# A change to a kernel

A Trainium2 kernel in Tile for eight cores. Each change is traced through the code before it is run; then its result is given, and at the end why.

## The inputs

From the reference program:

~~~python
kernel_name = 'mk_macaron_d1_jaxref_r4_4f53df'
~~~

The reference program's inputs, by name, type and shape, before any split over the cores:

~~~text
L0_attn_x: bfloat16 [8, 2048, 256]
L0_attn_Uq: bfloat16 [8, 32, 32]
L0_attn_Vq: bfloat16 [8, 32, 32]
L0_attn_bq: bfloat16 [8, 32]
L0_attn_Uk: bfloat16 [8, 32, 32]
L0_attn_Vk: bfloat16 [8, 32, 32]
L0_attn_bk: bfloat16 [8, 32]
L0_attn_Uv: bfloat16 [8, 32, 32]
L0_attn_Vv: bfloat16 [8, 32, 32]
L0_attn_bv: bfloat16 [8, 32]
L0_ffn_w_router: bfloat16 [256]
L0_ffn_W_qkv: bfloat16 [768, 256]
L0_ffn_W_out: bfloat16 [256, 256]
L0_ffn_g1: bfloat16 [256]
L0_ffn_g2: bfloat16 [256]
L0_ffn_W1: bfloat16 [682, 256]
L0_ffn_W2: bfloat16 [682, 256]
L0_ffn_W3: bfloat16 [256, 682]
~~~

## The kernel

This version passes the check below.

~~~python
import numpy as np
import concourse.bass as bass
import concourse.tile as tile
from concourse import mybir
BF = mybir.dt.bfloat16
F16 = mybir.dt.float16
F32 = mybir.dt.float32
I32 = mybir.dt.int32
ACT = mybir.ActivationFunctionType
ALU = mybir.AluOpType
AX = mybir.AxisListType
P = 128
T = 2048
D = 256
NT = 16
NX = 270
ALLC = ("core_a", "core_b", "hbm")
def input_shard_spec():
    return {"L0_attn_x": (ALLC, None, None)}
def kernel(tc, ins, outs):
    Kern(tc, ins, outs).run()
class Kern:
    def __init__(self, tc, ins, outs):
        self.tc, self.nc = tc, tc.nc
        self.ins = {k[3:]: v for k, v in ins.items()}
        self.out = outs[0]
    SHARED = {"f_P16": "g0", "rv15": "g0", "f_Pb": "g1", "rvf": "g1", "ub": "g4", "f_u": "g4", "wqkv": "g5", "AmT": "g5", "tk_j1": "g6", "f_q0p": "g6", "tk_j2": "g7", "f_q1p": "g7", "xn": "g2", "hn2": "g2", "xnT": "g3", "base": "g3", "raw": "rv"}
    def st(self, shape, dt, name, bufs=None):
        return self.sb.tile(shape, dt, name=name, tag=self.SHARED.get(name, name), bufs=bufs or 1)
    def pm(self, shape, dt=F32, name="pm"):
        return self.psm.tile(shape, dt, name=name, tag="m")
    def psc(self, shape, dt=F32):
        return self.pss.tile(shape, dt, name="sc", tag="sc")
    def copy(self, dst, src, act):
        if act:
            self.nc.scalar.activation(dst, src, ACT.Copy)
        else:
            self.nc.vector.tensor_copy(out=dst, in_=src)
    def rsqrt(self, y, v, shape, tag, steps=3):
        nc = self.nc
        t = self.st(shape, F32, "rs_t" + tag, bufs=2)
        ti = self.st(shape, I32, "rs_i" + tag, bufs=2)
        nc.vector.tensor_scalar(out=ti[:], in0=v.bitcast(I32), scalar1=1, scalar2=None, op0=ALU.logical_shift_right)
        nc.vector.tensor_scalar(out=y.bitcast(I32), in0=ti[:], scalar1=-1.0, scalar2=float(0x5F3759DF), op0=ALU.mult, op1=ALU.add)
        for _ in range(steps):
            nc.vector.scalar_tensor_tensor(out=t[:], in0=y, scalar=-0.5, in1=y, op0=ALU.mult, op1=ALU.mult)
            nc.vector.tensor_tensor(out=t[:], in0=t[:], in1=v, op=ALU.mult)
            nc.vector.scalar_tensor_tensor(out=y, in0=t[:], scalar=1.5, in1=y, op0=ALU.add, op1=ALU.mult)
    def split3(self, dst, src, shape, tag, n=3):
        nc = self.nc
        r = self.st(shape, F32, "sp" + tag, bufs=2)
        cur = src
        for i in range(n):
            nc.vector.tensor_copy(out=dst(i), in_=cur)
            if i < n - 1:
                nc.vector.tensor_tensor(out=r[:], in0=cur, in1=dst(i), op=ALU.subtract)
                cur = r[:]
    def run(self):
        tc, nc = self.tc, self.nc
        with (
            tc.tile_pool(name="sb", bufs=1) as self.sb,
            tc.psum_pool(name="psm", bufs=2) as self.psm,
            tc.psum_pool(name="pss", bufs=2) as self.pss,
            tc.psum_pool(name="psa", bufs=2) as self.psa,
        ):
            self.load()
            self.stats1()
            self.stream()
            self.ffn2()
    def load(self):
        tc, nc, st, ins = self.tc, self.nc, self.st, self.ins
        x = ins["attn_x"][0].rearrange("(p t) d -> p t d", p=P)
        self.xe = xe = st([P, NT, NX], BF, "xe")
        for i in range(4):
            (nc.sync if i % 2 == 0 else nc.scalar).dma_start(out=xe[:, 4 * i : 4 * i + 4, 0:D], in_=x[:, 4 * i : 4 * i + 4, :])
        i128 = np.eye(P, dtype=np.float32)
        tri = np.triu(np.ones((P, P), np.float32), 1)
        row = np.broadcast_to(np.arange(1, P + 1, dtype=np.float32), (P, P))
        pc = np.arange(P, dtype=np.float32)[:, None]
        blk = (np.arange(P)[:, None] // 32 == np.arange(4)[None, :]).astype(np.float32)
        ids = np.stack([np.broadcast_to(pc, (P, NT)), np.broadcast_to(np.arange(NT, dtype=np.float32), (P, NT))], 2).reshape(P, 32)
        dl = -(np.arange(P)[:, None] % 32 == np.arange(4)[None, :]).astype(np.float32)
        tbl = np.concatenate([i128, tri, row, pc, pc + 1, blk, ids, dl], 1).astype(np.float32)
        W = tbl.shape[1]
        dr = nc.inline_tensor(np.ascontiguousarray(tbl), name="ctab")
        self.ct = ct = st([P, W], F32, "ct")
        nc.sync.dma_start(out=ct[:], in_=dr[:, :])
        self.idf = ct[:, 0:P]
        self.cp, self.cp1 = ct[:, 384:385], ct[:, 385:386]
        blk4 = ct[:, 386:390]
        self.dl = ct[:, 422:426]
        self.wb = wb = st([P, D], BF, "wb")
        nc.scalar.dma_start(out=wb[:], in_=ins["ffn_w_router"][:].partition_broadcast(P))
        uv = st([P, 6, 2, 32], BF, "uv")
        for i, n in enumerate(("Uq", "Vq", "Uk", "Vk", "Uv", "Vv")):
            (nc.sync, nc.scalar)[i % 2].dma_start(out=uv[:, i], in_=ins["attn_" + n][:, :, :].rearrange("(c j) o r -> (j o) c r", c=2))
        bqk_b = st([P, 4], BF, "bqk_b")
        nc.sync.dma_start(out=bqk_b[:, 0:2], in_=ins["attn_bq"][:, :].rearrange("(c j) o -> (j o) c", c=2))
        nc.scalar.dma_start(out=bqk_b[:, 2:4], in_=ins["attn_bk"][:, :].rearrange("(c j) o -> (j o) c", c=2))
        self.bvb = bvb = st([P, D], BF, "bvb")
        nc.sync.dma_start(out=bvb[:], in_=ins["attn_bv"][:, :].rearrange("h o -> (h o)").partition_broadcast(P))
        gb = st([P, 4], BF, "gb")
        nc.sync.dma_start(out=gb[:, 0:2], in_=ins["ffn_g1"][:].rearrange("(c p) -> p c", p=P))
        nc.scalar.dma_start(out=gb[:, 2:4], in_=ins["ffn_g2"][:].rearrange("(c p) -> p c", p=P))
        wqkv = st([P, 6, D], BF, "wqkv")
        nc.sync.dma_start(out=wqkv[:], in_=ins["ffn_W_qkv"][:, :].rearrange("(c p) d -> p c d", p=P))
        wout = st([P, 2, D], BF, "wout")
        nc.scalar.dma_start(out=wout[:], in_=ins["ffn_W_out"][:, :].rearrange("(c p) d -> p c d", p=P))
        raw = st([P, 4608], BF, "raw")
        w12 = raw[:, 0:3072].rearrange("p (i c d) -> p i c d", i=2, c=6)
        nc.gpsimd.memset(w12[:, :, 5, :], 0.0)
        for i, n in enumerate(("ffn_W1", "ffn_W2")):
            nc.sync.dma_start(out=w12[:, i, 0:5], in_=ins[n][0:640, :].rearrange("(c p) d -> p c d", p=P))
            nc.scalar.dma_start(out=w12[0:42, i, 5], in_=ins[n][640:682, :])
        w3 = raw[:, 3072:4608].rearrange("p (c d) -> p c d", c=2)
        nc.gpsimd.memset(w3[:, :, 682:768], 0.0)
        nc.sync.dma_start(out=w3[:, :, 0:682], in_=ins["ffn_W3"][:, :].rearrange("(c p) d -> p c d", p=P))
        self.idb = st([P, P], BF, "idb")
        nc.vector.tensor_copy(out=self.idb[:], in_=self.idf)
        self.trib = st([P, P], BF, "trib")
        nc.vector.tensor_copy(out=self.trib[:], in_=ct[:, 128:256])
        self.rowb = st([P, P], BF, "rowb")
        nc.vector.tensor_copy(out=self.rowb[:], in_=ct[:, 256:384])
        self.onesb = st([P, P], BF, "onesb")
        nc.vector.memset(self.onesb[:], 1.0)
        self.ones16 = st([P, 16], F32, "ones16")
        nc.vector.memset(self.ones16[:], 1.0)
        nc.vector.tensor_copy(out=xe[:, :, 268:270], in_=ct[:, 390:422].rearrange("p (t two) -> p t two", two=2))
        self.bqk = st([P, 4], F32, "bqk")
        nc.vector.tensor_copy(out=self.bqk[:], in_=bqk_b[:])
        self.g = st([P, 4], F32, "g")
        nc.vector.tensor_copy(out=self.g[:], in_=gb[:])
        junk = st([P, D], F32, "junk", bufs=2)
        self.rc = rc = st([P, 2], F32, "rc")
        nc.vector.scalar_tensor_tensor(out=junk[:], in0=wb[:], scalar=1.0, in1=wb[:], op0=ALU.mult, op1=ALU.mult, accum_out=rc[:, 0:1])
        nc.vector.tensor_reduce(out=rc[:, 1:2], in_=wb[:], axis=AX.X, op=ALU.add)
        wn = st([P, 1], F32, "wn")
        wr = st([P, 1], F32, "wr")
        nc.vector.tensor_scalar(out=wn[:], in0=rc[:, 0:1], scalar1=1e-12, scalar2=None, op0=ALU.add)
        self.rsqrt(wr[:], wn[:], [P, 1], "w")
        bnd = st([P, 1], F32, "bnd")
        nc.vector.scalar_tensor_tensor(out=bnd[:], in0=wn[:], scalar=16.02, in1=wr[:], op0=ALU.mult, op1=ALU.mult)
        self.tw = tw = st([P, 5], F32, "tw")
        self.td = td = st([P, 4], F32, "td")
        for i in range(5):
            nc.vector.tensor_scalar(out=tw[:, i : i + 1], in0=bnd[:], scalar1=2.0 / 128 ** (i + 1), scalar2=None, op0=ALU.mult)
        for i in range(4):
            nc.vector.scalar_tensor_tensor(out=td[:, i : i + 1], in0=self.cp, scalar=tw[:, i + 1 : i + 2], in1=tw[:, i : i + 1], op0=ALU.mult, op1=ALU.subtract)
        self.lo0 = st([P, 1], F32, "lo0")
        nc.vector.tensor_scalar(out=self.lo0[:], in0=bnd[:], scalar1=-1.0, scalar2=None, op0=ALU.mult)
        self.thr0 = st([P, 1], F32, "thr0")
        nc.vector.scalar_tensor_tensor(out=self.thr0[:], in0=self.cp, scalar=tw[:, 0:1], in1=self.lo0[:], op0=ALU.mult, op1=ALU.add)
        ub = st([P, 6, 2, 4, 32], BF, "ub")
        for i in range(6):
            nc.gpsimd.tensor_tensor(
                out=ub[:, i], in0=uv[:, i].unsqueeze(2).to_broadcast([P, 2, 4, 32]),
                in1=blk4.unsqueeze(1).unsqueeze(3).to_broadcast([P, 2, 4, 32]), op=ALU.mult)
        self.wat = st([P, 3, 2, P], F16, "wat")
        for i in range(3):
            pt = self.pm([P, 2, P], BF)
            for c in range(2):
                nc.tensor.transpose(pt[:, c], ub[:, 2 * i, c].rearrange("p j r -> p (j r)"), self.idb[:])
            ut = st([P, 2, P], BF, "ut", bufs=2)
            nc.vector.tensor_copy(out=ut[:], in_=pt[:])
            pw = self.pm([P, 2, P])
            for c in range(2):
                nc.tensor.matmul(pw[:, c], ub[:, 2 * i + 1, c].rearrange("p j r -> p (j r)"), ut[:, c], start=True, stop=True)
            nc.vector.tensor_copy(out=self.wat[:, i], in_=pw[:])
        self.wqk = st([P, 2, 2, 16, 32], BF, "wqk")
        nc.gpsimd.memset(self.wqk[:], 0.0)
        self.wv = st([P, 2, D], BF, "wv")
        self.wo = st([P, 2, D], BF, "wo")
        self.w12t = st([P, 2, 2, 768], BF, "w12t")
        self.w3t = st([P, 6, D], BF, "w3t")
        k = 0
        def ev(dst, src, mul=None):
            nonlocal k
            k += 1
            if k % 2:
                nc.scalar.activation(dst, src, ACT.Copy, scale=mul or 1.0)
            elif mul:
                nc.vector.tensor_scalar(out=dst, in0=src, scalar1=mul, scalar2=None, op0=ALU.mult)
            else:
                nc.vector.tensor_copy(out=dst, in_=src)
        def tr(dst_src):
            pt = self.pm([P, 8, P], BF)
            for j, (_, s) in enumerate(dst_src):
                nc.tensor.transpose(pt[:, j], s, self.idb[:])
            return pt
        def ffn_weights():
            for i in range(2):
                yield
                pt = tr([(0, wqkv[:, 2 * i + oc, ic * P : ic * P + P]) for ic in range(2) for oc in range(2)])
                for ic in range(2):
                    ev(self.wqk[:, i, ic, :, 0:16], pt[:, 2 * ic : 2 * ic + 2].rearrange("p a (h e) -> p (a h) e", e=16))
            pt = tr([(0, wqkv[:, 4 + oc, ic * P : ic * P + P]) for ic in range(2) for oc in range(2)]
                    + [(0, wout[:, oc, ic * P : ic * P + P]) for ic in range(2) for oc in range(2)])
            ev(self.wv[:], pt[:, 0:4].rearrange("p (a b) e -> p a (b e)", a=2))
            ev(self.wo[:], pt[:, 4:8].rearrange("p (a b) e -> p a (b e)", a=2))
            yield
            for i in range(2):
                for ic in range(2):
                    pt = tr([(0, w12[:, i, oc, ic * P : ic * P + P]) for oc in range(6)])
                    ev(self.w12t[:, i, ic], pt[:, 0:6].rearrange("p a e -> p (a e)"))
                    yield
            for half in range(2):
                pt = tr([(0, w3[:, oc, (3 * half + j) * P : (3 * half + j) * P + P]) for j in range(3) for oc in range(2)])
                ev(self.w3t[:, 3 * half : 3 * half + 3], pt[:, 0:6].rearrange("p (a b) e -> p a (b e)", b=2), mul=0.5)
                yield
        self.ffn_weights = ffn_weights
    def row_stats(self, x, tiles, act_tiles, mv, dot, tag):
        nc, st = self.nc, self.st
        s12 = st([P, NT, 2], F32, "s12" + tag)
        nx0 = st([P, NT], F32, "nx0" + tag)
        for t in act_tiles:
            nc.gpsimd.tensor_scalar(out=nx0[:, t : t + 1], in0=x(t)[:, 0:1], scalar1=-1.0, scalar2=None, op0=ALU.mult)
        for t in tiles:
            xr = x(t)
            if t in act_tiles:
                for i, f in enumerate((ACT.Identity, ACT.Square)):
                    ja = st([P, D], F32, "junka", bufs=2)
                    nc.scalar.activation(ja[:], xr, f, bias=nx0[:, t : t + 1], accum_out=s12[:, t, i : i + 1])
            else:
                bs = st([P, 6], F32, "bs", bufs=4)
                nc.vector.bn_stats(out=bs[:], in_=xr)
                nc.vector.bn_aggr(out=mv[:, t, :], in_=bs[:])
            junk = st([P, D], F32, "junk", bufs=2)
            nc.vector.scalar_tensor_tensor(out=junk[:], in0=xr, scalar=1.0, in1=self.wb[:], op0=ALU.mult, op1=ALU.mult, accum_out=dot[:, t : t + 1])
        if act_tiles:
            a0, a1 = act_tiles[0], act_tiles[-1] + 1
            step = act_tiles[1] - act_tiles[0]
            sl = slice(a0, a1, step)
            nc.vector.tensor_scalar(out=s12[:, sl, 0], in0=s12[:, sl, 0], scalar1=1.0 / D, scalar2=None, op0=ALU.mult)
            nc.vector.tensor_tensor(out=mv[:, sl, 0], in0=s12[:, sl, 0], in1=nx0[:, sl], op=ALU.subtract)
            nc.vector.tensor_tensor(out=mv[:, sl, 1], in0=s12[:, sl, 0], in1=s12[:, sl, 0], op=ALU.mult)
            nc.vector.scalar_tensor_tensor(out=mv[:, sl, 1], in0=s12[:, sl, 1], scalar=1.0 / D, in1=mv[:, sl, 1], op0=ALU.mult, op1=ALU.subtract)
    def ln_score(self, q4, mv, dot, n, tag):
        nc, st = self.nc, self.st
        ve = st([P, n], F32, "lf_ve" + tag, bufs=2)
        m, r, s = (q4[:, i, :] for i in (0, 1, 3))
        nc.vector.tensor_scalar(out=ve[:], in0=mv[:, :, 1], scalar1=1e-5, scalar2=None, op0=ALU.add)
        u = st([P, n], F32, "lf_u" + tag, bufs=2)
        nc.vector.scalar_tensor_tensor(out=u[:], in0=mv[:, :, 0], scalar=self.rc[:, 1:2], in1=dot[:], op0=ALU.mult, op1=ALU.subtract)
        self.rsqrt(r, ve[:], [P, n], tag)
        nc.vector.scalar_tensor_tensor(out=s, in0=u[:], scalar=-1.0, in1=r, op0=ALU.mult, op1=ALU.mult)
        nc.vector.tensor_copy(out=m, in_=mv[:, :, 0])
    def ln_rms(self, q4, mv, n, tag):
        nc, st = self.nc, self.st
        r, rh = q4[:, 1, :], q4[:, 2, :]
        u = st([P, n], F32, "lf_u" + tag, bufs=2)
        w = st([P, n], F32, "lf_w" + tag, bufs=2)
        nc.vector.tensor_tensor(out=w[:], in0=r, in1=r, op=ALU.mult)
        nc.vector.tensor_tensor(out=w[:], in0=w[:], in1=mv[:, :, 1], op=ALU.mult)
        nc.vector.tensor_scalar(out=w[:], in0=w[:], scalar1=1e-6, scalar2=None, op0=ALU.add)
        self.rsqrt(u[:], w[:], [P, n], tag)
        nc.vector.tensor_tensor(out=rh, in0=u[:], in1=r, op=ALU.mult)
    def stats1(self):
        nc, st = self.nc, self.st
        mv = st([P, NT, 2], F32, "mv")
        dot = st([P, NT], F32, "dot")
        self.row_stats(lambda t: self.xe[:, t, 0:D], range(NT), list(range(1, NT, 2)), mv, dot, "A")
        self.q4 = q4 = st([P, 4, NT], F32, "q4")
        self.ln_score(q4, mv, dot, NT, "A")
        a = st([P, NT], F32, "a1")
        v1 = st([P, NT], F32, "v1")
        c = st([P, NT], F32, "c1")
        nc.vector.tensor_scalar(out=a[:], in0=q4[:, 1, :], scalar1=0.5, scalar2=1.0, op0=ALU.mult, op1=ALU.add)
        nc.vector.tensor_tensor(out=v1[:], in0=a[:], in1=a[:], op=ALU.mult)
        nc.vector.tensor_tensor(out=v1[:], in0=v1[:], in1=mv[:, :, 1], op=ALU.mult)
        nc.vector.tensor_scalar(out=v1[:], in0=v1[:], scalar1=1e-5, scalar2=None, op0=ALU.add)
        self.rsqrt(c[:], v1[:], [P, NT], "A")
        nc.vector.tensor_tensor(out=c[:], in0=c[:], in1=a[:], op=ALU.mult)
        self.xn = xn = st([P, NT, D], F16, "xn")
        nmc = st([P, NT], F32, "nmc")
        nc.vector.scalar_tensor_tensor(out=nmc[:], in0=q4[:, 0, :], scalar=-1.0, in1=c[:], op0=ALU.mult, op1=ALU.mult)
        def norm(t):
            if t in (3, 4, 5, 6, 7):
                nc.scalar.activation(xn[:, t], self.xe[:, t, 0:D], ACT.Identity, scale=c[:, t : t + 1], bias=nmc[:, t : t + 1])
            else:
                e = nc.vector if t in (15, 0, 1, 2) else nc.gpsimd
                e.tensor_scalar(out=xn[:, t], in0=self.xe[:, t, 0:D], scalar1=q4[:, 0, t : t + 1], scalar2=c[:, t : t + 1], op0=ALU.subtract, op1=ALU.mult)
        self.norm = norm
        self.mv = mv
    def topk(self, s, background=None):
        nc, st = self.nc, self.st
        sa = [self.psc([P, 8, P]) for _ in range(2)]
        for t in range(NT):
            nc.tensor.matmul(sa[t // 8][:, t % 8], s[:, t : t + 1].to_broadcast([P, P]), self.idf, start=True, stop=True)
        if background:
            background()
        tw, td = self.tw, self.td
        lo, thr = self.lo0, self.thr0
        for it in range(4):
            j1 = st([P, 1024], BF, "tk_j1")
            j2 = st([P, 1024], BF, "tk_j2")
            c1 = st([P, 1], F32, "tk_c1", bufs=2)
            c2 = st([P, 1], F32, "tk_c2", bufs=2)
            nc.scalar.activation(j2[:], sa[1][:].rearrange("p a b -> p (a b)"), ACT.Sign, scale=-1.0, bias=thr[:], accum_out=c2[:])
            nc.vector.tensor_scalar(out=j1[:], in0=sa[0][:].rearrange("p a b -> p (a b)"), scalar1=thr[:], scalar2=None, op0=ALU.is_gt, op1=ALU.add, accum_out=c1[:])
            kc = st([P, 1], F32, "tk_kc", bufs=2)
            nc.vector.tensor_scalar(out=kc[:], in0=c1[:], scalar1=-1.0, scalar2=128.0 - 512.0, op0=ALU.mult, op1=ALU.add)
            ind = st([P, 1], BF, "tk_ind", bufs=2)
            nc.vector.scalar_tensor_tensor(out=ind[:], in0=c2[:], scalar=-0.5, in1=kc[:], op0=ALU.mult, op1=ALU.is_ge)
            pn = self.pm([P, 1])
            nc.tensor.matmul(pn[:], self.onesb[:], ind[:], start=True, stop=True)
            l1 = st([P, 1], F32, "tk_l1", bufs=2)
            nc.vector.scalar_tensor_tensor(out=l1[:], in0=tw[:, it : it + 1], scalar=-1.0 if it < 3 else -4.0, in1=lo[:], op0=ALU.mult, op1=ALU.add)
            ci = st([P, 1], F32, "tk_ci", bufs=2)
            nc.vector.tensor_tensor(out=ci[:], in0=lo[:], in1=td[:, it : it + 1], op=ALU.add)
            if it < 3:
                thr = st([P, 1], F32, "tk_thr", bufs=2)
                nc.vector.scalar_tensor_tensor(out=thr[:], in0=pn[:], scalar=tw[:, it : it + 1], in1=ci[:], op0=ALU.mult, op1=ALU.add)
            lo = st([P, 1], F32, "tk_lo", bufs=2)
            nc.vector.scalar_tensor_tensor(out=lo[:], in0=pn[:], scalar=tw[:, it : it + 1], in1=l1[:], op0=ALU.mult, op1=ALU.add)
        m = st([P, NT], BF, "tk_m", bufs=2)
        nc.vector.tensor_scalar(out=m[:], in0=s, scalar1=lo[:], scalar2=None, op0=ALU.is_gt)
        return m
    def scan(self, m, n):
        nc, st = self.nc, self.st
        sc = st([P, NT], BF, "px_s", bufs=2)
        nc.vector.tensor_tensor_scan(out=sc[:, 0:n], data0=self.ones16[:, 0:n], data1=m[:, 0:n], initial=0.0, op0=ALU.mult, op1=ALU.add)
        return sc
    def onehot(self, slot, name, eng):
        sel = self.st([P, NT, P], BF, name)
        for t in range(NT):
            eng[t % len(eng)].tensor_scalar(out=sel[:, t], in0=self.rowb[:], scalar1=slot[:, t : t + 1], scalar2=None, op0=ALU.is_equal)
        return sel
    def select1(self):
        nc, st = self.nc, self.st
        m = self.topk(self.q4[:, 3, :], lambda: [self.norm(t) for t in [15] + list(range(15))])
        sc = self.scan(m, 15)
        pp = self.pm([P, 3])
        nc.tensor.matmul(pp[:, 0:1], self.trib[:], sc[:, 14:15], start=True, stop=True)
        nc.tensor.matmul(pp[:, 1:2], self.trib[:], m[:, 15:16], start=True, stop=True)
        nc.tensor.matmul(pp[:, 2:3], self.onesb[:], sc[:, 14:15], start=True, stop=True)
        pf = st([P, 3], F32, "s1_pf")
        nc.vector.tensor_copy(out=pf[:], in_=pp[:])
        slot = st([P, NT], F32, "slot")
        slb = st([P, NT], BF, "slb")
        nc.vector.tensor_scalar(out=slot[:, 0:15], in0=sc[:, 0:15], scalar1=pf[:, 0:1], scalar2=None, op0=ALU.add)
        nc.vector.tensor_scalar(out=slot[:, 15:16], in0=pf[:, 1:2], scalar1=pf[:, 2:3], scalar2=1.0, op0=ALU.add, op1=ALU.add)
        mf = st([P, NT], F32, "mf")
        nc.vector.scalar_tensor_tensor(out=mf[:], in0=slot[:], scalar=128.5, in1=m[:], op0=ALU.is_lt, op1=ALU.mult)
        nc.vector.tensor_tensor(out=slb[:], in0=slot[:], in1=mf[:], op=ALU.mult)
        um = st([P, NT], F32, "um")
        nc.vector.tensor_scalar(out=um[:], in0=mf[:], scalar1=-1.0, scalar2=1.0, op0=ALU.mult, op1=ALU.add)
        self.rk = rk = st([P, 1], F32, "rk15")
        nc.vector.tensor_tensor(out=rk[:], in0=self.cp1, in1=pf[:, 1:2], op=ALU.subtract)
        nc.vector.tensor_scalar(out=rk[:], in0=rk[:], scalar1=um[:, 15:16], scalar2=mf[:, 15:16], op0=ALU.mult, op1=ALU.subtract)
        self.slot = slot
        nc.vector.tensor_tensor(out=slot[:], in0=slot[:], in1=mf[:], op=ALU.mult)
        self.slb, self.um = slb, um
        self.Am = st([P, 15, P], BF, "Am")
        self.Dm = st([P, 15, P], BF, "Dm")
        self.xnT = st([P, 2, T], F16, "xnT")
        self.QT = st([P, 2, T], F16, "QT")
        self.KT = st([P, 2, T], F16, "KT")
        self.V = st([P, NT, 8, 33], F16, "V")
        nc.gpsimd.memset(self.V[:, :, :, 32:33], 1.0)
    def perm_block(self, b):
        nc = self.nc
        n = min(4, 15 - 4 * b)
        (nc.gpsimd if b else nc.vector).tensor_tensor(
            out=self.Dm[:, 4 * b : 4 * b + n], in0=self.idb[:].unsqueeze(1).to_broadcast([P, n, P]),
            in1=self.um[:, 4 * b : 4 * b + n].unsqueeze(2).to_broadcast([P, n, P]), op=ALU.mult)
        pb = self.pm([P, 4, P])
        for j in range(n):
            nc.tensor.matmul(pb[:, j], self.slb[:, 4 * b + j : 4 * b + j + 1].to_broadcast([P, P]), self.idb[:], start=True, stop=True)
        nc.vector.tensor_scalar(out=self.Am[:, 4 * b : 4 * b + n], in0=pb[:, 0:n], scalar1=self.rk[:], scalar2=None, op0=ALU.is_equal)
    def permute(self, b, c, act):
        nc = self.nc
        n = min(4, 15 - 4 * b)
        pt = self.pm([P, 4, P])
        cs = slice(c * P, c * P + P)
        nc.tensor.matmul(pt[:, 0:n], self.xn[:, 15, cs], self.Am[:, 4 * b : 4 * b + n], start=True, stop=False, skip_group_check=True)
        for j in range(n):
            nc.tensor.matmul(pt[:, j], self.xn[:, 4 * b + j, cs], self.Dm[:, 4 * b + j], start=False, stop=j == n - 1, skip_group_check=True)
        self.copy(self.xnT[:, c, 512 * b : 512 * b + n * P].rearrange("p (a e) -> p a e", e=P), pt[:, 0:n], act)
    def proj_qk(self, i, c, s0, s1, act):
        nc = self.nc
        dst = (self.QT, self.KT)[i]
        pq = self.pm([P, 512])
        nc.tensor.matmul(pq[:, 0 : s1 - s0], self.wat[:, i, c], self.xnT[:, c, s0:s1], start=True, stop=True)
        b = self.bqk[:, 2 * i + c : 2 * i + c + 1]
        if act:
            nc.scalar.activation(dst[:, c, s0:s1], pq[:, 0 : s1 - s0], ACT.Identity, bias=b)
        else:
            nc.vector.tensor_scalar(out=dst[:, c, s0:s1], in0=pq[:, 0 : s1 - s0], scalar1=b, scalar2=None, op0=ALU.add)
    def proj_v(self, c, t0, n, act):
        nc = self.nc
        pv = self.pm([P, 4, P])
        for j in range(n):
            t = t0 + j
            nc.tensor.matmul(pv[:, j], self.xnT[:, c, t * P : t * P + P], self.wat[:, 2, c], start=True, stop=True)
        self.copy(self.V[:, t0 : t0 + n, 4 * c : 4 * c + 4, 0:32], pv[:, 0:n].rearrange("p t (h e) -> p t h e", e=32), act)
    def stream(self):
        nc, st = self.nc, self.st
        self.mv2 = st([P, NT, 2], F32, "mv2")
        self.dot2 = st([P, NT], F32, "dot2")
        self.q42 = st([P, 4, NT], F32, "q42")
        self.xe2 = st([P, NT, NX], F16, "xe2")
        self.x2 = st([P, NT, D], F32, "x2")
        self.tid = st([P, NT], F32, "tid")
        self.part = {}
        self.acc = {}
        self.pend = []
        self.select1()
        first = [(0, 0), (0, 1), (1, 0), (1, 1), (0, 2), (0, 3), (1, 2), (1, 3)] + [(2, hp) for hp in range(4)]
        rest = [(3, hp) for hp in range(4)]
        lead = [(0, 0, kt) for kt in range(15)]
        units = [(qb, hp, kt) for qb, hp in first[1:] for kt in range(15)]
        late = [(qb, hp, 15) for qb, hp in sorted(first)] + [(qb, hp, kt) for qb, hp in rest for kt in range(NT)]
        for b in range(4):
            n = min(4, 15 - 4 * b)
            self.perm_block(b)
            self.permute(b, 0, False)
            self.proj_qk(1, 0, 512 * b, 512 * b + n * P, b == 0)
            if b == 0:
                self.proj_qk(0, 0, 0, 512, False)
            self.proj_v(0, 4 * b, n, False)
            for u in lead[4 * b : 4 * b + 4]:
                self.unit(u)
        side = self.side_early()
        for i, u in enumerate(units):
            self.unit(u)
            next(side, None)
        for _ in side:
            pass
        side = self.side_late()
        for u in late:
            self.unit(u)
            next(side, None)
        for _ in side:
            pass
        self.unit(None)
    def unit(self, u):
        nc, st = self.nc, self.st
        if u:
            qb, hp, kt = u
            ps = self.psc([P, 2, 512])
            for hh in range(2):
                h = 2 * hp + hh
                rg = slice(32 * (h % 4), 32 * (h % 4) + 32)
                nc.tensor.matmul(ps[:, hh], self.KT[rg, h // 4, kt * P : kt * P + P], self.QT[rg, h // 4, qb * 512 : qb * 512 + 512], start=True, stop=True)
            pt = st([P, 2, 512], BF, "pt", bufs=4)
            exp = nc.scalar.activation(pt[:], ps[:], ACT.Exp, scale=float(1.0 / np.sqrt(32.0)))
            self.pend.append((u, pt))
        while len(self.pend) > (2 if u else 0):
            (qb, hp, kt), pt = self.pend.pop(0)
            early = qb < 3
            first = kt == 0 or (early and kt == 15)
            last = kt == 15 or (early and kt == 14)
            if first:
                self.acc[qb, hp] = self.psa.tile([P, 2, 4, 33], F32, name="acc", tag="acc")
            a = self.acc[qb, hp]
            for hh in range(2):
                for q in range(4):
                    nc.tensor.matmul(a[:, hh, q], pt[:, hh, q * P : q * P + P], self.V[:, kt, 2 * hp + hh], start=first and hh == 0 and q == 0, stop=last, skip_group_check=True)
            if last and kt == 14:
                pa = self.part[qb, hp] = st([P, 2, 4, 33], F32, "part%d%d" % (qb, hp))
                nc.vector.tensor_copy(out=pa[:], in_=a[:])
            elif last:
                self.finish_pair(qb, hp, a)
    def finish_pair(self, qb, hp, a):
        nc, st = self.nc, self.st
        v = a
        if (qb, hp) in self.part:
            v = self.part[qb, hp]
            nc.vector.tensor_tensor(out=v[:], in0=a[:], in1=v[:], op=ALU.add)
        v = v[:].rearrange("p h q e -> p q h e")
        rc = st([P, 4, 2], F32, "oa_rc", bufs=2)
        nc.vector.reciprocal(out=rc[:], in_=v[:, :, :, 32])
        on = st([P, 4, 2, 32], F32, "oa_n", bufs=2)
        nc.vector.tensor_tensor(out=on[:], in0=v[:, :, :, 0:32], in1=rc[:].unsqueeze(3).to_broadcast([P, 4, 2, 32]), op=ALU.mult)
        dst = self.x2[:, 4 * qb : 4 * qb + 4, 64 * hp : 64 * hp + 64]
        nc.vector.tensor_tensor(out=dst, in0=dst, in1=on[:].rearrange("p j h e -> p j (h e)"), op=ALU.add)
        if hp == 3:
            self.finish_block(qb)
    def side_early(self):
        nc, st = self.nc, self.st
        self.proj_qk(0, 0, 512, 1024, False)
        yield
        for b in range(4):
            n = min(4, 15 - 4 * b)
            self.permute(b, 1, False)
            yield
            self.proj_qk(1, 1, 512 * b, 512 * b + n * P, False)
            yield
            if b < 2:
                self.proj_qk(0, 1, 512 * b, 512 * b + 512, False)
                yield
            self.proj_v(1, 4 * b, n, False)
            yield
        q4 = self.q4
        self.ln_rms(q4, self.mv, NT, "A")
        self.split3(lambda i: self.xe[:, :, 256 + 4 * i : 260 + 4 * i].rearrange("p t q -> p q t"), q4[:], [P, 4, NT], "A")
        yield
        self.sel = self.onehot(self.slot, "sel", [nc.gpsimd])
        yield
        yield from self.ffn1()
        for c in range(2):
            for b in (2, 3):
                self.proj_qk(0, c, 512 * b, 512 * b + 512, False)
                yield
        for t in range(8):
            self.residual(t)
            yield
    def side_late(self):
        nc, st = self.nc, self.st
        for t in range(8, 15):
            self.residual(t)
            yield
        pr = self.pm([P, P])
        nc.tensor.matmul(pr[:], self.rk[:].to_broadcast([P, P]), self.idf, start=True, stop=True)
        rkb = st([P, P], BF, "rkb")
        nc.vector.tensor_copy(out=rkb[:], in_=pr[:])
        yield
        self.AmT = st([P, 15, P], BF, "AmT")
        for t in range(15):
            nc.gpsimd.tensor_scalar(out=self.AmT[:, t], in0=rkb[:], scalar1=self.slot[:, t : t + 1], scalar2=None, op0=ALU.is_equal)
            yield
    def gather(self, sel, xe, ncol):
        nc = self.nc
        pg = self.pm([P, ncol])
        for t in range(NT):
            nc.tensor.matmul(pg[:], sel[:, t], xe[:, t, 0:ncol], start=t == 0, stop=t == NT - 1)
        return pg
    def two(self, dst, src, prec, scale=None):
        nc = self.nc
        if prec:
            if scale is None:
                nc.vector.tensor_copy(out=dst[:, 0], in_=src)
                nc.vector.tensor_tensor(out=dst[:, 1], in0=src, in1=dst[:, 0], op=ALU.subtract)
            else:
                nc.vector.tensor_scalar(out=dst[:, 0], in0=src, scalar1=scale, scalar2=None, op0=ALU.mult)
                nc.vector.scalar_tensor_tensor(out=dst[:, 1], in0=src, scalar=scale, in1=dst[:, 0], op0=ALU.mult, op1=ALU.subtract)
        else:
            nc.scalar.activation(dst[:, 0], src, ACT.Copy, scale=scale if scale is not None else 1.0)
    def trans2(self, src, prec, scales):
        nc, st = self.nc, self.st
        dst = st([P, 2, 2, P], BF, "tr2", bufs=2)
        pt = self.pm([P, 2, P], F32 if prec else BF)
        for c in range(2):
            nc.tensor.transpose(pt[:, c], src[:, c * P : c * P + P], self.idf if prec else self.idb[:])
        if scales is None:
            self.two(dst[:].rearrange("p h c s -> p h (c s)"), pt[:].rearrange("p c s -> p (c s)"), prec)
        else:
            for c in range(2):
                self.two(dst[:, :, c], pt[:, c], prec, scales[c])
        return dst
    def rows(self, pg):
        nc, st = self.nc, self.st
        xg = st([P, NX], F32, "xg")
        nc.vector.tensor_copy(out=xg[:], in_=pg[:])
        qs = st([P, 4], F32, "qs")
        nc.vector.tensor_reduce(out=qs[:], in_=xg[:, 256:268].rearrange("p (i q) -> p q i", q=4), axis=AX.X, op=ALU.add)
        xs = st([P, D], F32, "f_xs")
        nc.vector.tensor_scalar(out=xs[:], in0=xg[:, 0:D], scalar1=qs[:, 0:1], scalar2=qs[:, 1:2], op0=ALU.subtract, op1=ALU.mult)
        return xg, qs, xs
    def ffn(self, xs, hT, s, prec):
        nc, st = self.nc, self.st
        hl = (0, 1) if prec else (0,)
        dt, idn = (F32, self.idf) if prec else (BF, self.idb[:])
        tg = "p" if prec else "b"
        pb = self.pm([P, P])
        nc.tensor.matmul(pb[:], s.to_broadcast([P, P]), self.idf, start=True, stop=True)
        mk = st([P, 2, P], BF, "f_mk")
        nc.vector.tensor_scalar(out=mk[:, 0], in0=pb[:], scalar1=s, scalar2=-30000.0, op0=ALU.is_lt, op1=ALU.mult)
        nc.vector.tensor_scalar(out=mk[:, 1], in0=pb[:], scalar1=s, scalar2=-30000.0, op0=ALU.is_gt, op1=ALU.mult)
        yield
        qk = []
        ops = [(ic, h) for h in hl for ic in range(2)]
        for i in range(2):
            pq = self.pm([P, 4, P])
            for oc in range(4):
                for n, (ic, h) in enumerate(ops):
                    nc.tensor.matmul(pq[:, oc], self.wqk[:, i, ic].rearrange("p a e -> p (a e)")[:, oc * P : oc * P + P], hT[:, h, ic], start=n == 0, stop=n == len(ops) - 1)
            q = st([P, 4, P], dt, "f_q%d%s" % (i, tg))
            if i == 0:
                nc.vector.tensor_scalar(out=q[:], in0=pq[:], scalar1=0.25, scalar2=None, op0=ALU.mult)
            else:
                self.copy(q[:], pq[:], not prec)
            qk.append(q)
            yield
        qT, kT = qk
        pv = self.pm([P, D])
        for n, (ic, h) in enumerate(ops):
            nc.tensor.matmul(pv[:], hT[:, h, ic], self.wv[:, ic], start=n == 0, stop=n == len(ops) - 1)
        if prec:
            v17 = st([P, 2, 16, 17], F16, "f_v16")
            nc.gpsimd.memset(v17[:, 0, :, 16:17], 1.0)
            nc.gpsimd.memset(v17[:, 1, :, 16:17], 0.0)
            src = pv[:].rearrange("p (h e) -> p h e", e=16)
            nc.vector.tensor_copy(out=v17[:, 0, :, 0:16], in_=src)
            nc.vector.tensor_tensor(out=v17[:, 1, :, 0:16], in0=src, in1=v17[:, 0, :, 0:16], op=ALU.subtract)
        else:
            v17 = st([P, 1, 16, 17], BF, "f_vb")
            nc.gpsimd.memset(v17[:, 0, :, 16:17], 1.0)
            nc.scalar.activation(v17[:, 0, :, 0:16], pv[:].rearrange("p (h e) -> p h e", e=16), ACT.Copy)
        yield
        def scores(j0, which, extra):
            if prec:
                ps = [self.pm([P, 4, P]) for _ in range(2)]
            else:
                t = self.psc([P, 2, 4, P])
                ps = [t[:, 0], t[:, 1]]
            rgs = [slice(32 * (j0 + i), 32 * (j0 + i) + 32) for i in range(2)]
            for i in range(2):
                nc.tensor.matmul(ps[i][:] if prec else ps[i], self.idb[:], mk[:, which].unsqueeze(1).to_broadcast([P, 4, P]), start=True, stop=False, skip_group_check=True)
            if extra is not None:
                for i in range(2):
                    nc.tensor.matmul(ps[i][:] if prec else ps[i], self.onesb[rgs[i], :], extra[rgs[i]], start=False, stop=False, skip_group_check=True)
            a, b = (qT, kT) if which == 0 else (kT, qT)
            for c in range(4):
                for i in range(2):
                    nc.tensor.matmul(ps[i][:, c], a[rgs[i], c], b[rgs[i], c], start=False, stop=c == 3, skip_group_check=True)
            return ps if prec else t
        mx = st([P, 4, 32], BF, "f_mx")
        nc.gpsimd.memset(mx[:], 0.0)
        for j0 in (0, 2):
            ps = scores(j0, 0, None)
            if prec:
                for i in range(2):
                    nc.vector.tensor_reduce(out=mx[:, j0 + i, 0:4], in_=ps[i][:], axis=AX.X, op=ALU.max)
            else:
                nc.vector.tensor_reduce(out=mx[:, j0 : j0 + 2, 0:4], in_=ps[:], axis=AX.X, op=ALU.max)
            yield
        pmx = self.pm([P, P], BF)
        nc.tensor.transpose(pmx[:], mx[:].rearrange("p j c -> p (j c)"), self.idb[:])
        mT = st([P, 4, P], BF, "f_mT")
        nc.vector.tensor_tensor(out=mT[:], in0=pmx[:].unsqueeze(1).to_broadcast([P, 4, P]), in1=self.dl.unsqueeze(2).to_broadcast([P, 4, P]), op=ALU.mult)
        yield
        PT = st([P, 2, 4, 4, P], F16, "f_P16") if prec else st([P, 1, 4, 4, P], BF, "f_Pb")
        for j0 in (0, 2):
            ps = scores(j0, 1, mT)
            if prec:
                for i in range(2):
                    pf32 = st([P, 4, P], F32, "f_P32", bufs=2)
                    nc.scalar.activation(pf32[:], ps[i][:], ACT.Exp)
                    nc.vector.tensor_copy(out=PT[:, 0, j0 + i], in_=pf32[:])
                    nc.vector.tensor_tensor(out=PT[:, 1, j0 + i], in0=pf32[:], in1=PT[:, 0, j0 + i], op=ALU.subtract)
            else:
                nc.scalar.activation(PT[:, 0, j0 : j0 + 2], ps[:], ACT.Exp)
            yield
        po = self.pm([P, 16, 17])
        pairs = [(0, 0), (0, 1), (1, 0)] if prec else [(0, 0)]
        for h in range(16):
            for n, (a, b) in enumerate(pairs):
                nc.tensor.matmul(po[:, h], PT[:, a, h % 4, h // 4], v17[:, b, h], start=n == 0, stop=n == len(pairs) - 1)
        rcp = st([P, 16], F32, "f_rc")
        nc.vector.reciprocal(out=rcp[:], in_=po[:, :, 16])
        o = st([P, 16, 16], dt, "f_o" + tg)
        nc.vector.tensor_tensor(out=o[:], in0=po[:, :, 0:16], in1=rcp[:].unsqueeze(2).to_broadcast([P, 16, 16]), op=ALU.mult)
        yield
        oT = self.trans2(o[:].rearrange("p h e -> p (h e)"), prec, None)
        pa = self.pm([P, D])
        for n, (ic, h) in enumerate(ops):
            nc.tensor.matmul(pa[:], oT[:, h, ic], self.wo[:, ic], start=n == 0, stop=n == len(ops) - 1)
        self.y = y = st([P, D], F32, "f_y")
        nc.vector.tensor_tensor(out=y[:], in0=pa[:], in1=xs, op=ALU.add)
        yield
        junk = st([P, D], F32, "junk", bufs=2)
        ss = st([P, 2], F32, "f_ss")
        nc.vector.scalar_tensor_tensor(out=junk[:], in0=y[:], scalar=1.0 / D, in1=y[:], op0=ALU.mult, op1=ALU.mult, accum_out=ss[:, 0:1])
        nc.vector.tensor_scalar(out=ss[:, 0:1], in0=ss[:, 0:1], scalar1=1e-6, scalar2=None, op0=ALU.add)
        self.rsqrt(ss[:, 1:2], ss[:, 0:1], [P, 1], "f", 3 if prec else 2)
        yield
        h2 = st([P, D], dt, "f_h2" + tg)
        nc.vector.tensor_scalar(out=h2[:], in0=y[:], scalar1=ss[:, 1:2], scalar2=None, op0=ALU.mult)
        hT = self.trans2(h2[:], prec, [self.g[:, 2 + c : 3 + c] for c in range(2)])
        yield
        u = st([P, 2, 6, P], BF, "f_u")
        for k in range(2):
            oc0, oc1 = 3 * k, 3 * k + 3
            ab = []
            for i in range(2):
                pab = self.pm([P, 3, P])
                for oc in range(oc0, oc1):
                    for n, (ic, h) in enumerate(ops):
                        nc.tensor.matmul(pab[:, oc - oc0], self.w12t[:, i, ic, oc * P : oc * P + P], hT[:, h, ic], start=n == 0, stop=n == len(ops) - 1)
                ab.append(pab)
            yield
            th = st([P, 3, P], F32, "f_th", bufs=2)
            nc.scalar.activation(th[:], ab[0][:], ACT.Tanh, scale=0.5)
            nc.vector.scalar_tensor_tensor(out=th[:], in0=th[:], scalar=1.0, in1=ab[0][:], op0=ALU.add, op1=ALU.mult)
            if prec:
                nc.vector.tensor_tensor(out=th[:], in0=th[:], in1=ab[1][:], op=ALU.mult)
                nc.gpsimd.tensor_copy(out=u[:, 0, oc0:oc1], in_=th[:])
                nc.gpsimd.tensor_tensor(out=u[:, 1, oc0:oc1], in0=th[:], in1=u[:, 0, oc0:oc1], op=ALU.subtract)
            else:
                nc.vector.tensor_tensor(out=u[:, 0, oc0:oc1], in0=th[:], in1=ab[1][:], op=ALU.mult)
            yield
        pf = self.pm([P, D])
        ops = [(oc, h) for oc in range(6) for h in hl]
        for n, (oc, h) in enumerate(ops):
            nc.tensor.matmul(pf[:], u[:, h, oc], self.w3t[:, oc], start=n == 0, stop=n == len(ops) - 1)
        nc.vector.tensor_tensor(out=y[:], in0=pf[:], in1=y[:], op=ALU.add)
        yield
    def ffn1(self):
        nc, st = self.nc, self.st
        yield from self.ffn_weights()
        pg = self.gather(self.sel, self.xe, NX)
        xg, qs, xs = self.rows(pg)
        yield
        h0 = st([P, D], F32, "f_h0")
        nc.vector.tensor_scalar(out=h0[:], in0=xg[:, 0:D], scalar1=qs[:, 0:1], scalar2=qs[:, 2:3], op0=ALU.subtract, op1=ALU.mult)
        hT = self.trans2(h0[:], True, [self.g[:, c : c + 1] for c in range(2)])
        yield
        yield from self.ffn(xs[:], hT, qs[:, 3:4], True)
        y = self.y
        x1 = self.x2[:, 15, :]
        nc.vector.scalar_tensor_tensor(out=x1, in0=y[:], scalar=0.5, in1=xg[:, 0:D], op0=ALU.mult, op1=ALU.add)
        nc.vector.scalar_tensor_tensor(out=self.tid[:, 15:16], in0=xg[:, 268:269], scalar=16.0, in1=xg[:, 269:270], op0=ALU.mult, op1=ALU.add)
        bs = st([P, 6], F32, "bs", bufs=4)
        mv = st([P, 2], F32, "mvs")
        nc.vector.bn_stats(out=bs[:], in_=x1)
        nc.vector.bn_aggr(out=mv[:], in_=bs[:])
        rr = st([P, 1], F32, "rrs")
        nc.vector.tensor_scalar(out=mv[:, 1:2], in0=mv[:, 1:2], scalar1=1e-5, scalar2=None, op0=ALU.add)
        self.rsqrt(rr[:], mv[:, 1:2], [P, 1], "f")
        xl = st([P, D], F16, "xl")
        nc.vector.tensor_scalar(out=xl[:], in0=x1, scalar1=mv[:, 0:1], scalar2=rr[:], op0=ALU.subtract, op1=ALU.mult)
        yield
        pt = self.pm([P, 2, P])
        idh = st([P, P], F16, "idh")
        nc.vector.tensor_copy(out=idh[:], in_=self.idf)
        for c in range(2):
            nc.tensor.matmul(pt[:, c], xl[:, c * P : c * P + P], idh[:], start=True, stop=True)
        nc.vector.tensor_copy(out=self.xnT[:, :, 1920:2048], in_=pt[:])
        nc.vector.tensor_tensor(out=x1, in0=x1, in1=self.bvb[:], op=ALU.add)
        yield
        for c in range(2):
            for i in (1, 0):
                self.proj_qk(i, c, 1920, 2048, False)
            self.proj_v(c, 15, 1, False)
            yield
    def residual(self, t):
        nc, st = self.nc, self.st
        pg = self.pm([P, NX])
        nc.tensor.matmul(pg[:], self.Dm[:, t], self.xe[:, t], start=True, stop=False)
        nc.tensor.matmul(pg[:], self.Am[:, t], self.xe[:, 15], start=False, stop=True)
        st8 = st([P, 16], F32, "r_st", bufs=2)
        nc.vector.tensor_reduce(out=st8[:, 0:4], in_=pg[:, 256:268].rearrange("p (i q) -> p q i", q=4), axis=AX.X, op=ALU.add)
        nc.vector.tensor_scalar(out=st8[:, 4:5], in0=st8[:, 1:2], scalar1=0.5, scalar2=1.0, op0=ALU.mult, op1=ALU.add)
        nc.vector.scalar_tensor_tensor(out=st8[:, 5:6], in0=st8[:, 0:1], scalar=-0.5, in1=st8[:, 1:2], op0=ALU.mult, op1=ALU.mult)
        nc.vector.tensor_scalar(out=self.x2[:, t], in0=pg[:, 0:D], scalar1=st8[:, 4:5], scalar2=st8[:, 5:6], op0=ALU.mult, op1=ALU.add)
        nc.vector.tensor_scalar(out=st8[:, 6:7], in0=pg[:, 268:269], scalar1=16.0, scalar2=None, op0=ALU.mult)
        nc.vector.tensor_tensor(out=self.tid[:, t : t + 1], in0=st8[:, 6:7], in1=pg[:, 269:270], op=ALU.add)
        nc.gpsimd.tensor_tensor(out=self.x2[:, t], in0=self.x2[:, t], in1=self.bvb[:], op=ALU.add)
    def finish_block(self, qb):
        nc, st = self.nc, self.st
        ts = slice(4 * qb, 4 * qb + 4)
        tail = qb == 3
        if qb == 0:
            self.hn2 = st([P, NT, D], BF, "hn2")
            self.base = st([P, NT, D], BF, "base")
        self.row_stats(lambda t: self.x2[:, t], range(4 * qb, 4 * qb + 4), [13, 15] if tail else [], self.mv2, self.dot2, "B")
        q, mv = self.q42[:, :, ts], self.mv2[:, ts]
        self.ln_score(q, mv, self.dot2[:, ts], 4, "B")
        if tail:
            self.m2 = self.topk(self.q42[:, 3, :])
        self.ln_rms(q, mv, 4, "B")
        for t in range(4 * qb, 4 * qb + 4):
            nc.gpsimd.tensor_scalar(out=self.hn2[:, t], in0=self.x2[:, t], scalar1=self.q42[:, 0, t : t + 1], scalar2=self.q42[:, 2, t : t + 1], op0=ALU.subtract, op1=ALU.mult)
        self.split3(lambda i: self.xe2[:, ts, 256 + 4 * i : 260 + 4 * i].rearrange("p t q -> p q t"), q, [P, 4, 4], "B")
        ii = st([P, 3, 4], I32, "fb_i", bufs=2)
        nc.vector.tensor_copy(out=ii[:, 0], in_=self.tid[:, ts])
        nc.vector.tensor_scalar(out=ii[:, 1], in0=ii[:, 0], scalar1=4, scalar2=None, op0=ALU.logical_shift_right)
        nc.vector.tensor_scalar(out=ii[:, 2], in0=ii[:, 0], scalar1=15, scalar2=None, op0=ALU.bitwise_and)
        nc.vector.tensor_copy(out=self.xe2[:, ts, 268:270].rearrange("p t q -> p q t"), in_=ii[:, 1:3])
        ab = st([P, 2, 4], F32, "fb_ab", bufs=2)
        nc.vector.tensor_scalar(out=ab[:, 0], in0=q[:, 1], scalar1=0.5, scalar2=1.0, op0=ALU.mult, op1=ALU.add)
        nc.vector.scalar_tensor_tensor(out=ab[:, 1], in0=q[:, 0], scalar=-0.5, in1=q[:, 1], op0=ALU.mult, op1=ALU.mult)
        for j in range(4):
            t = 4 * qb + j
            nc.gpsimd.tensor_copy(out=self.xe2[:, t, 0:D], in_=self.x2[:, t])
            nc.vector.tensor_scalar(out=self.base[:, t], in0=self.x2[:, t], scalar1=ab[:, 0, j : j + 1], scalar2=ab[:, 1, j : j + 1], op0=ALU.mult, op1=ALU.add)
        n = 3 if tail else 4
        rv = self.exchange(self.base[:, 4 * qb : 4 * qb + n], [P, n, D], "rv")
        o = self.out[:, :, :].rearrange("r (p t) d -> p r t d", p=P)
        nc.sync.dma_start(out=o[:, :, 4 * qb : 4 * qb + n, :], in_=rv[:])
    def exchange(self, src, shape, tag):
        tc = self.tc
        rv = self.st([P, 8] + list(shape[1:]), BF, tag)
        with tc.collective(replica_groups=[list(range(8))], shared_outs=[rv[:]], sems=1) as cc:
            (sem,) = cc.sems
            inc = cc.remote_dma_broadcast_einops(rv[:], src, remote_sem=sem, repeat="R p n f -> S p R n f")
            cc.wait_inc(sem, inc, acquire=[rv[:]])
        return rv
    def scatter(self, rv, j, tag):
        tc, nc, st = self.tc, self.nc, self.st
        ids = st([P, 8], I32, tag + "_id")
        for r in range(8):
            nc.vector.tensor_scalar(out=ids[:, r : r + 1], in0=rv[:, r, j, 256:258].bitcast(I32), scalar1=float(T * r), scalar2=None, op0=ALU.add)
        flat = self.out[:, :, :].rearrange("b t d -> (b t) d")
        for r in range(8):
            d = nc.gpsimd.indirect_dma_start(
                out=flat, out_offset=bass.IndirectOffsetOnAxis(ap=ids[:, r : r + 1], axis=0),
                in_=rv[:, r, j, 0:D], in_offset=None)
            d = d.ins if hasattr(d, "ins") else d.inst
            tc.declare_no_dep(d, group=tag, reason="the cores' rows are disjoint")
            tc.add_to_no_dep_group(tag, d)
    def ffn2(self):
        nc, st = self.nc, self.st
        m = self.m2
        sc = self.scan(m, 16)
        pp = self.pm([P, 1])
        nc.tensor.matmul(pp[:], self.trib[:], sc[:, 15:16], start=True, stop=True)
        slot = st([P, NT], F32, "slot2")
        nc.vector.scalar_tensor_tensor(out=slot[:], in0=sc[:], scalar=pp[:, 0:1], in1=m[:], op0=ALU.add, op1=ALU.mult)
        sel = self.onehot(slot, "sel", [nc.vector])
        ph = self.pm([P, 2, P])
        for c in range(2):
            for t in range(NT):
                nc.tensor.matmul(ph[:, c], self.hn2[:, t, c * P : c * P + P], sel[:, t], start=t == 0, stop=t == NT - 1)
        hT = st([P, 2, 2, P], BF, "tr2", bufs=2)
        for c in range(2):
            nc.scalar.activation(hT[:, 0, c], ph[:, c], ACT.Copy, scale=self.g[:, c : c + 1])
        pg = self.gather(sel, self.xe2, NX)
        xg, qs, xs = self.rows(pg)
        for _ in self.ffn(xs[:], hT, qs[:, 3:4], False):
            pass
        y = self.y
        fin = st([P, 1, 258], BF, "fin")
        tf = st([P, 1], F32, "tf")
        nc.vector.scalar_tensor_tensor(out=tf[:], in0=xg[:, 268:269], scalar=16.0, in1=xg[:, 269:270], op0=ALU.mult, op1=ALU.add)
        nc.vector.tensor_copy(out=fin[:, 0, 256:258].bitcast(I32), in_=tf[:])
        nc.vector.scalar_tensor_tensor(out=fin[:, 0, 0:D], in0=y[:], scalar=0.5, in1=xg[:, 0:D], op0=ALU.mult, op1=ALU.add)
        r15 = st([P, 2, 258], BF, "r15")
        p15 = self.pm([P, D])
        for t in range(15):
            nc.tensor.matmul(p15[:], self.AmT[:, t], self.base[:, t], start=t == 0, stop=t == 14)
        nc.scalar.activation(r15[:, 0, 0:D], p15[:], ACT.Copy)
        nc.gpsimd.memset(r15[:, 0, 256:258], 0.0)
        nc.gpsimd.tensor_copy(out=r15[:, 1, 0:D], in_=self.base[:, 15])
        nc.vector.tensor_copy(out=r15[:, 1, 256:258].bitcast(I32), in_=self.tid[:, 15:16])
        rv = self.exchange(r15[:], [P, 2, 258], "rv15")
        o = self.out[:, :, :].rearrange("r (p t) d -> p r t d", p=P)
        nc.sync.dma_start(out=o[:, :, 15, :], in_=rv[:, :, 0, 0:D])
        self.scatter(rv, 1, "s15")
        rf = self.exchange(fin[:], [P, 1, 258], "rvf")
        self.scatter(rf, 0, "fin")
~~~

## The check

Each version is built for the chip and then run in the instruction-level simulator with its race detector on. The run must end, and the outputs must be finite and agree with the reference within bounds. A version can fail by a data race, a semaphore race, a deadlock, NaN or inf, wrong values, a read of memory that it has not written, or a refusal by the build. The simulator fills memory that was never written with NaN and refuses most reads of bytes that still belong to an earlier tile. Tile gives a tile its slot at its first write; tiles of one tag take their slots in the order in which the code first writes them, while other ready work may be reordered; a deadlock over slots is found when the kernel is built. The race detector takes semaphore waits and drains, with what follows from them, as order. Queue order serves between TensorE's matmuls and transposes, except in the row-tile case below; on another engine it does not order a compute instruction's write after an earlier compute instruction's read, whatever the distance. It also counts as data races, when nothing orders them, two engines on one PSUM bank and 32-partition quadrant, reads included; two matmuls from different row tiles of one tiling mode into one bank and quadrant; and two Pool instructions in which different Q7 cores both read or both write the same 16 partitions, the cores being counted from each operand's start partition. A wait on an engine's compute instruction covers its earlier compute instructions. Most reads of SBUF or PSUM bytes last written under another tensor's name are refused, padding included.

## Change 1, to the kernel above

~~~diff
--- before.py
+++ after.py
@@ -421,9 +421,12 @@
             for u in lead[4 * b : 4 * b + 4]:
                 self.unit(u)
         side = self.side_early()
+        n = 0
         for i, u in enumerate(units):
             self.unit(u)
-            next(side, None)
+            n -= 1
+            if n <= 0:
+                n = next(side, 1000)
         for _ in side:
             pass
         side = self.side_late()
@@ -479,32 +482,33 @@
     def side_early(self):
         nc, st = self.nc, self.st
         self.proj_qk(0, 0, 512, 1024, False)
-        yield
+        yield 1
         for b in range(4):
             n = min(4, 15 - 4 * b)
             self.permute(b, 1, False)
-            yield
+            yield 1
             self.proj_qk(1, 1, 512 * b, 512 * b + n * P, False)
-            yield
+            yield 1
             if b < 2:
                 self.proj_qk(0, 1, 512 * b, 512 * b + 512, False)
-                yield
+                yield 1
             self.proj_v(1, 4 * b, n, False)
-            yield
+            yield 1
         q4 = self.q4
         self.ln_rms(q4, self.mv, NT, "A")
         self.split3(lambda i: self.xe[:, :, 256 + 4 * i : 260 + 4 * i].rearrange("p t q -> p q t"), q4[:], [P, 4, NT], "A")
-        yield
+        yield 1
         self.sel = self.onehot(self.slot, "sel", [nc.gpsimd])
-        yield
-        yield from self.ffn1()
+        yield 1
+        for _ in self.ffn1():
+            yield 3
         for c in range(2):
             for b in (2, 3):
                 self.proj_qk(0, c, 512 * b, 512 * b + 512, False)
-                yield
+                yield 1
         for t in range(8):
             self.residual(t)
-            yield
+            yield 1
     def side_late(self):
         nc, st = self.nc, self.st
         for t in range(8, 15):
~~~

### Trace

1. The diff, hunk by hunk.
   - `stream`: adds a counter `n = 0`. `next(side, None)` after every unit becomes `n -= 1; if n <= 0: n = next(side, 1000)`.
   - `side_early`: each bare `yield` becomes `yield 1`. `yield from self.ffn1()` becomes `for _ in self.ffn1(): yield 3`.
   - No tile, tag, shape, bank or operand is altered. Only the position of side work among the attention units in program order moves. Buffers placed differently include `QT`, `KT`, `V`, `xnT`, `x2`, `tid`, and the `m` PSUM tiles.

2. Meaning of the counter. At i = 0, n goes 0 to -1, so the first step runs and n becomes 1. At i = 1, n goes to 0 and the second step runs. A yield of 1 therefore gives one step per unit, as before. After a yield of 3, the values are 2, 1, 0, so the next step comes three units later. The name `n` in `stream` is last used for the permutation width before this loop; the reset to 0 follows that loop, so nothing else reads it.

3. Do the generators hand over the right values? `ffn1` uses `yield from self.ffn_weights()` and `yield from self.ffn(...)`, all bare yields giving None. The new loop discards that value and yields 3. No None reaches `n`, so `n -= 1` never fails. When the generator ends, the default 1000 exceeds the remaining units. The drain `for _ in side: pass` accepts any value. This closes.

4. Count of steps before `ffn1`. `proj_qk(0, 0, 512, 1024)` is 1. For b = 0 and 1 there are 4 yields each, for b = 2 and 3 there are 3 each: 14. `ln_rms` with `split3` is 1 and `onehot` is 1. The total is 17, at i = 0 to 16.

5. Count of yields in `ffn1`.
   - `ffn_weights`: 2 in the `wqk` loop, 1 after `wo`, 4 for `w12t`, 2 for `w3t`: 9.
   - After `rows` and after `hT`: 2.
   - `ffn`: `mk` 1, q and k 2, `v17` 1, first score loop 2, `mT` 1, second score loop 2, `o` 1, `y` 1, `ss` 1, `h2` 1, the `u` loop 4, the end 1: 18.
   - After `xl` 1, after `x1` plus `bvb` 1, the last loop 2: 4.
   The sum is 33.

6. Positions of the paced steps. Step 18, the first `ffn1` yield, runs at i = 17. Step 18 + j runs at i = 17 + 3j for j = 0 to 32. A middle one, j = 16, is at i = 65. The last `ffn1` yield, j = 32, is at i = 17 + 96 = 113. The next step, which leaves `ffn1` and enters `for c in range(2): for b in (2, 3): self.proj_qk(0, c, 512 * b, ...)`, runs after unit i = 116.

7. Positions of the units. `units` holds `first[1:]` with 15 key tiles each, 165 in all. The pairs in order are (0,1) 0–14, (1,0) 15–29, (1,1) 30–44, (0,2) 45–59, (0,3) 60–74, (1,2) 75–89, (1,3) 90–104, (2,0) 105–119, (2,1) 120–134, (2,2) 135–149, (2,3) 150–164.

8. Are the c = 1 operands in time for i = 45? Pair (0,2) has h = 4 and 5, so it reads `KT[rg, 1, ...]` and `QT[rg, 1, 0:512]`. Those come from steps 2 to 15, at i = 1 to 14. `V` for c = 1 comes in the same steps. Query block 1 for c = 0 is written by step 1 at i = 0, before pair (1,0) at i = 15. Key columns reach 1920, enough for kt up to 14. These close.

9. Is `QT[:, 0, 1024:1536]` written before pair (2,0) reads it? Unit i = 105 issues `nc.tensor.matmul(ps[:, hh], self.KT[rg, h // 4, ...], self.QT[rg, h // 4, qb * 512 : qb * 512 + 512], ...)` with qb = 2 and hp = 0, hence columns 1024 to 1535 of c = 0. Writers of `QT` for c = 0 traced by then: `proj_qk(0, 0, 0, 512)` in `stream` and `proj_qk(0, 0, 512, 1024)` in step 1. The 1920:2048 write in `ffn1` covers only block 3's tail. The writer of 1024:1536 is step 51, after unit 116.

10. Could the scheduler repair this? Dependencies follow the order in which the code writes instructions. A read traced before the write is held as a write-after-read, so the projection comes after the matmuls of units 105 to 116 and cannot be moved ahead of them. Could the bytes hold something else valid? `QT` has its own tag with one buffer and is created once in `select1`; nothing else writes that range. The twelve units kt = 0 to 11 of pair (2,0) therefore read never-written SBUF, which the simulator fills with NaN.

11. The old schedule for comparison: step 51 fell at i = 50, well before 105. The 3x pacing of 33 steps is what moves it by 66 units.

12. Remaining places. Steps 52 to 54 run at i = 117 to 119, so columns 1024:1536 for c = 1 exist before i = 135. Block 3 queries exist before `late`. Residuals for t = 0 to 7 end at i = 127, and `x2` is first accumulated by `finish_pair` in `late`, since early pairs only fill `part`. `m` tiles keep their own order, because units take PSUM from `pss` and `psa` only. No new slot cycle appears.

13. Weighing. One fault stands, certain on every schedule: score matmuls of pair (2,0) at kt = 0 to 11 read `QT` columns that no earlier instruction wrote. If the read itself were let through, NaN would follow through `Exp` into `part20` and the outputs. The first thing met is the read of unwritten memory, so the forecast is a failure of that kind, with NaN as the other name for the same fault.

Verdict before the run: it reads memory that it has not written, or goes out of bounds (chance of passing: 2 in 100).

### Result

The version read memory that it had not written, or went out of bounds.

~~~text
concourse.bass_interp.WorkerFailure: Worker process crashed during simulation: 1 (exit code 1), 2 (exit code 1), 3 (exit code 1), 4 (exit code 1), 5 (exit code 1), 6 (exit code 1), 7 (exit code 1), 8 (exit code 1)
Worker 1 raised RuntimeError: Attempt to read data for sbuf tensor QT_527 (id: 156) accessed memory that's uninitialized
(The other workers' errors are in this exception's `raised`, and on stderr.)
~~~

## Trying a fix

Step 9 found it: the message's uninitialized read of "QT_527" is the read of `QT` columns 1024:1536 at unit 105, before their projection. That block must be projected before `ffn1`; block 3 must stay after it, since `ffn1` writes `xnT` columns 1920:2048.

~~~diff
--- before.py
+++ after.py
@@ -501,10 +501,12 @@
         self.sel = self.onehot(self.slot, "sel", [nc.gpsimd])
         yield 1
+        for c in range(2):
+            self.proj_qk(0, c, 1024, 1536, False)
+            yield 1
         for _ in self.ffn1():
             yield 3
         for c in range(2):
-            for b in (2, 3):
-                self.proj_qk(0, c, 512 * b, 512 * b + 512, False)
-                yield 1
+            self.proj_qk(0, c, 1536, 2048, False)
+            yield 1
         for t in range(8):
             self.residual(t)
~~~

Both query block 2 projections now run after units 17 and 18, from `xnT` columns already permuted, well before unit 105. The steps of `ffn1` run from unit 19 to 115, block 3 follows at 118 and 119, and residuals end at 127, inside the 165 units. No tile is added and the `m` order stays free of cycles. A small risk remains of a race that the crash hid. Chance of passing: 93 in 100.

The patched version passed the check.

The run confirms that the read of unwritten `QT` is gone and that no second fault shows in the check; the patched version was not run on a chip. It cures the fault and keeps the threefold pacing, while `ffn1` starts two units later. "That block must be projected before `ffn1`" is too strong: its `c = 0` part only has to be traced before unit 105 and its `c = 1` part before unit 135, so both could also stand between steps of `ffn1`. "block 3 must stay after it" holds for one call over columns 1536:2048 only in that the call must follow `ffn1`'s write of `xnT` columns 1920:2048; columns 1536:1920 alone could go earlier, because `ffn1` itself projects columns 1920:2048 of `QT`.

## Why change 1 failed

The rule, from the code and the check: a read must follow its write in program order, since a write traced later is only ordered after it. Before the change, the pace of one step per unit alone put the projection ahead of its reader in program order, and the dependency that makes the reader wait follows from that order. A chip would be harmed: its scores would use whatever bytes lay there (not run).

The trace in hindsight. The forecast was right. Steps 6, 7 and 9 decided it, and their counts hold when recounted. The result settles step 13's choice between the unwritten read and NaN: the simulator refused the read itself. The pass of the patched version bears out the cause, since it moved the block 2 projections and left the pacing alone.

To carry over. When the pacing of interleaved side work changes, recount the unit index at which each producer now runs and compare it with the index of its first consumer. If a producer is moved earlier instead, check that its own inputs are written by then.
